# A change to a kernel

A Trainium2 kernel in Tile for eight cores. Each change is traced through the code before it is run; then its result is given, and at the end why.

## The inputs

From the reference program:

~~~python
kernel_name = 'mk_adj_preln_d4_adj_r2_d4028e'
~~~

The reference program's inputs, by name, type and shape, before any split over the cores:

~~~text
x: bfloat16 [3327, 256]
adj: bfloat16 [3327, 3327]
L0_gnn_W: bfloat16 [256, 256]
L0_gnn_a: bfloat16 [512, 1]
L0_gnn_wtrans: bfloat16 [512, 256]
L1_gnn_W: bfloat16 [256, 256]
L1_gnn_b: bfloat16 [256]
L2_gnn_weight: bfloat16 [256, 256]
L3_gnn_t: bfloat16 [1]
L3_gnn_weight: bfloat16 [256, 256]
~~~

## The kernel

This version passes the check below.

~~~python
from contextlib import ExitStack
from concourse import bass, mybir
from concourse.masks import make_identity
ALU = mybir.AluOpType
ACT = mybir.ActivationFunctionType
AX = mybir.AxisListType
BF = mybir.dt.bfloat16
F32 = mybir.dt.float32
I32 = mybir.dt.int32
N = 3327
D = 256
OWN = 416
NT = 4
SZ = [112, 112, 96, 96]
OFF = [0, 112, 224, 320]
KN = [7, 7, 6, 6]
K0 = [0, 7, 14, 20]
NK = 26
TAIL = 12
SH = 2
RING = 6
PW = 416 + SH
EPS = 1e-5
GROUPS = [list(range(8))]
def input_shard_spec():
    return {}
def kernel(tc, ins, outs):
    nc = tc.nc
    x, adj, out = ins["x"], ins["adj"], outs[0]
    with (
        tc.sbuf_pool(name="sb", bufs=1) as sb,
        tc.sbuf_pool(name="wk", bufs=2) as wk,
        tc.psum_pool(name="ps", bufs=1) as ps,
    ):
        def acc_tile(t, shape, dt, nm):
            return ps.tile(shape, dt, name=nm, tag=f"acc{t}")
        def z_tile(shape, dt, nm):
            return ps.tile(shape, dt, name=nm, tag="z", bufs=2)
        def m_tile(shape, dt, nm):
            return ps.tile(shape, dt, name=nm, tag="m", bufs=2)
        def load_rows(eng, pid, dst, src, f, t, between=None, body_=True, tail_=True):
            body = bass.AP(src, 0, [[NK * f, 128], [f, NK - 1], [1, f]])
            kn = KN[t] - (t == 3)
            rows = body[bass.ds(pid * 16, 16), K0[t]:K0[t] + kn, :].rearrange("p a f -> a p f")
            if body_:
                eng.dma_start(out=dst[0:16 * kn, t, 0:f], in_=rows)
            if t == 3 and tail_:
                tail = bass.AP(src, (NK - 1) * f, [[NK * f, 127], [1, f]])
                last = (pid * OWN + (OWN - 1)) % N
                eng.dma_start(out=dst[80:95, t, 0:f], in_=tail[bass.ds(pid * 16, 15), :])
                if between is not None:
                    between()
                eng.dma_start(out=dst[95:96, t, 0:f], in_=src[bass.ds(last, 1), :])
        front = ExitStack()
        front.enter_context(tc.manual_schedule())
        class Exchange:
            def __init__(self, dst, w):
                self.dst, self.w = dst, w
                self.es = ExitStack()
                self.cc = self.es.enter_context(tc.collective(replica_groups=GROUPS, shared_outs=[dst[:]], sems=NT))
                self.inc = [0] * NT
            def view(self, t):
                return self.dst[:, K0[t]:K0[t] + KN[t], 0:self.w]
            def send(self, t, src):
                self.inc[t] = self.cc.remote_dma_broadcast_einops(
                    self.view(t), src[:SZ[t], 0:self.w], remote_sem=self.cc.sems[t],
                    repeat="R (a p) f -> S (R p) a f", sizes={"p": 16})
            def wait(self, t):
                self.cc.wait_inc(self.cc.sems[t], self.inc[t], acquire=[self.view(t)])
            def close(self):
                self.es.close()
        W0 = sb.tile([128, 2, D], BF, name="W0")
        abc = sb.tile([128, 2, D], BF, name="abc")
        xin = sb.tile([128, NT, D], BF, name="xin")
        A = sb.tile([128, NT, 3328], BF, name="A")
        idf = sb.tile([128, 128], F32, name="idf")
        idb = sb.tile([128, 128], BF, name="idb")
        epst = sb.tile([128, 1], F32, name="epst")
        m1t = sb.tile([128, 1], F32, name="m1t")
        onesW = sb.tile([128, 34], BF, name="onesW")
        onesA, onesR = onesW[:, 2:34], onesW[:, 0:32]
        U2B = sb.tile([128, NK, 32], BF, name="U2B")
        c128 = sb.tile([128, 128], BF, name="c128")
        sel = sb.tile([128, 3], F32, name="sel")
        mv = sb.tile([128, NT, 2], F32, name="mv")
        wh1 = sb.tile([128, NT], F32, name="wh1")
        T = sb.tile([128, NK, OWN], BF, name="T")
        PM = sb.tile([128, 2 * NK + RING, PW], BF, name="PM")
        MP, MM = PM[:, 0:NK], PM[:, NK:2 * NK]
        PX = sb.tile([128, NK + RING, OWN], BF, name="PX")
        rxA = sb.tile([128, NK, D + 2], BF, name="rxA")
        rxB = sb.tile([128, NK, D], BF, name="rxB")
        hM = sb.tile([128, NK, D], BF, name="hM")
        warm = hM[:, 0:2, :].rearrange("p k f -> p (k f)")
        nc.vector.memset(warm, 0.0)
        nc.gpsimd.memset(A[:, 0, N:N + 1], 0.0)
        nc.vector.memset(A[64:128, 3, N:N + 1], 0.0)
        nc.scalar.dma_start(out=W0[:], in_=ins["L0_gnn_W"][:, :].rearrange("(b p) f -> p b f", p=128))
        nc.scalar.dma_start(out=abc[:], in_=ins["L0_gnn_a"][:, :].rearrange("(w f) o -> (o w) f", w=2).partition_broadcast(128))
        nc.scalar.preload_act_table_set("natural_log_exp_and_others")
        pid_s = nc.sync.partition_id()
        pid_a = nc.scalar.partition_id()
        pid_g = nc.gpsimd.partition_id()
        load_rows(nc.sync, pid_s, xin, x, D, 0)
        load_rows(nc.sync, pid_s, A, adj, N, 0)
        load_rows(nc.gpsimd, pid_g, xin, x, D, 1)
        make_identity(nc, idf[:])
        load_rows(nc.scalar, pid_a, xin, x, D, 2)
        load_rows(nc.scalar, pid_a, xin, x, D, 3)
        ex = Exchange(rxA, D + 2)
        def keep_warm(n, src, w):
            for _ in range(n):
                nc.tensor.matmul(w[:], lhsT=src[:, 0:128], rhs=src, start=True, stop=True)
        hot = acc_tile(3, [128, 416], F32, "warmup")
        keep_warm(7, warm[:, 0:416], hot)
        nc.vector.memset(c128[:], 1.0 / 128)
        nc.vector.memset(epst[:], EPS)
        nc.vector.memset(m1t[:], -1.0)
        nc.vector.memset(onesW[:], 0.0)
        nc.vector.memset(onesW[:, 2:3], 1.0)
        nc.vector.memset(mv[:], 1.0)
        nc.gpsimd.memset(wh1[:], 0.0)
        nc.gpsimd.memset(U2B[:], 0.0)
        nc.gpsimd.memset(MP[:, :, 0:1], 1.0)
        nc.gpsimd.memset(A[:, 1:3, N:N + 1], 0.0)
        for t in (1, 2):
            load_rows(nc.sync, pid_s, A, adj, N, t)
        load_rows(nc.sync, pid_s, A, adj, N, 3, body_=False)
        nc.gpsimd.memset(MP[:, :, 1:2], 0.0)
        nc.gpsimd.affine_select(out=MP[:, NK - 1, 0:1], in_=MP[:, NK - 1, 0:1], compare_op=ALU.is_ge, fill=0.0, base=126, pattern=[[0, 1]], channel_multiplier=-1)
        def cols(t):
            return slice(SH + OFF[t], SH + OFF[t] + SZ[t])
        trs = {}
        def transposes(t, tj, tag):
            s = SZ[t]
            At = A[:s, t, :].rearrange("i (P k) -> i k P", k=NK)
            alloc = {"z": z_tile, "m": m_tile}.get(tag) or (lambda *a: acc_tile(tag, *a))
            pt = alloc([128, KN[tj], s], BF, f"tr{t}_{tj}")
            for a in range(KN[tj]):
                nc.tensor.matmul(pt[:, a, :], lhsT=At[:, K0[tj] + a, :], rhs=idb[:s, :s], is_transpose=True, start=True, stop=True)
            trs[t, tj] = pt
        def evac(t, tj, act=False):
            dst = T[:, K0[tj]:K0[tj] + KN[tj], OFF[t]:OFF[t] + SZ[t]]
            if act:
                nc.scalar.copy(dst, trs[t, tj][:])
            else:
                nc.vector.tensor_copy(dst, trs[t, tj][:])
        def mask(t, tj, eng=None):
            ks = slice(K0[tj], K0[tj] + KN[tj])
            (eng or nc.vector).tensor_scalar(out=MP[:, ks, cols(t)], in0=T[:, ks, OFF[t]:OFF[t] + SZ[t]], scalar1=0.0, scalar2=None, op0=ALU.is_gt)
        def strip_sum(pd, c, first, final, ones, src):
            nc.tensor.matmul(pd[32 * c:32 * c + 32, :], lhsT=ones, rhs=src, start=first, stop=final, tile_position=(0, 32 * c), skip_group_check=True)
        def stat(t):
            st = wk.tile([128, 6], F32, name="st")
            nc.vector.bn_stats(out=st[:SZ[t]], in_=xin[:SZ[t], t, :])
            nc.vector.bn_aggr(out=mv[:SZ[t], t, :], in_=st[:SZ[t]])
        lnv = sb.tile([128, NT], F32, name="lnv")
        rstd = sb.tile([128, NT], F32, name="rstd")
        nmr = sb.tile([128, NT], F32, name="nmr")
        mine0 = sb.tile([128, NT, D + 2], BF, name="mine0")
        own2 = sb.tile([128, NT], F32, name="own2")
        wab = sb.tile([128, 2, D], F32, name="wab")
        def inv_std(p):
            nc.scalar.activation(out=lnv[:, p], in_=mv[:, p, 1], func=ACT.Ln, bias=epst[:])
            nc.scalar.activation(out=rstd[:, p], in_=lnv[:, p], func=ACT.Exp, scale=-0.5)
        def shift(p):
            nc.vector.scalar_tensor_tensor(out=nmr[:, p], in0=mv[:, p, 0], scalar=-1.0, in1=rstd[:, p], op0=ALU.mult, op1=ALU.mult)
        def h0(t):
            s = SZ[t]
            nc.scalar.activation(out=mine0[:s, t, 0:D], in_=xin[:s, t, :], func=ACT.Relu, scale=rstd[:s, t:t + 1], bias=nmr[:s, t:t + 1])
        def dot(t, w, out):
            s = SZ[t]
            junk = wk.tile([128, D], F32, name="junk")
            nc.vector.tensor_tensor_reduce(out=junk[:s], in0=mine0[:s, t, 0:D], in1=wab[:s, w, :], scale=1.0, scalar=0.0, op0=ALU.mult, op1=ALU.add, accum_out=out[:s, t:t + 1])
        def split(p, s):
            hi, lo = mine0[:s, p, D], mine0[:s, p, D + 1]
            nc.vector.tensor_copy(hi, own2[:s, p])
            nc.vector.tensor_tensor(out=lo, in0=own2[:s, p], in1=hi, op=ALU.subtract)
        LO, HI = slice(0, 2), slice(2, 4)
        nc.vector.tensor_copy(idb[:], idf[:])
        W0T = wk.tile([128, 2, D], BF, name="W0T", tag="junk")
        acb = wk.tile([128, 4, 128], BF, name="acb", tag="junk")
        pt0 = m_tile([128, 2, D], BF, "pt0")
        for ob in range(2):
            for ib in range(2):
                nc.tensor.matmul(pt0[:, ob, ib * 128:(ib + 1) * 128], lhsT=W0[:, ib, ob * 128:(ob + 1) * 128], rhs=idb[:], is_transpose=True, start=True, stop=True)
        pa = m_tile([128, 4, 128], F32, "pa")
        for w in range(2):
            for b in range(2):
                nc.tensor.matmul(pa[:, 2 * w + b, :], lhsT=abc[:, w, b * 128:(b + 1) * 128], rhs=c128[:], start=True, stop=True)
        keep_warm(3, warm[:, 0:416], hot)
        nc.vector.tensor_copy(W0T[:], pt0[:])
        nc.scalar.copy(acb[:], pa[:])
        pws = {}
        for w in (1, 0):
            pws[w] = m_tile([128, D], F32, "pw")
            for b in range(2):
                nc.tensor.matmul(pws[w][:], lhsT=acb[:, 2 * w + b, :], rhs=W0T[:, b, :], start=(b == 0), stop=(b == 1))
        pcw = z_tile([128, 2, 2], F32, "pcw")
        for ib in range(2):
            for w in range(2):
                for b in range(2):
                    nc.tensor.matmul(pcw[:, ib, w:w + 1], lhsT=W0T[:, b, ib * 128:(ib + 1) * 128], rhs=acb[:, 2 * w + b, 0:1], start=(b == 0), stop=(b == 1))
        wacb = sb.tile([128, 2, 2], BF, name="wacb")
        def norms():
            for w in range(2):
                for b in range(2):
                    wcol = wacb[:, b, w:w + 1]
                    nc.tensor.matmul(pn[:, w:w + 1], lhsT=wcol.to_broadcast([128, 128]), rhs=wcol, start=(w == 0 and b == 0), stop=(b == 1), skip_group_check=True)
        pn = z_tile([128, 2], F32, "pn")
        nrm = sb.tile([128, 2], F32, name="nrm")
        lim = sb.tile([128, 1], F32, name="lim")
        fast = sb.tile([128, 1], F32, name="fast")
        sc = sb.tile([128, 1], F32, name="sc")
        fl = sb.tile([1, 1], I32, name="fl")
        xr = sb.tile([128, NT, D], F32, name="xr")
        Wt = sb.tile([128, 4, D], BF, name="Wt")
        w1bc = sb.tile([128, OWN], F32, name="w1bc")
        rho = sb.tile([128, OWN], BF, name="rho")
        def own_scores(t):
            s = SZ[t]
            nc.tensor.matmul(pb[:, OFF[t]:OFF[t] + s], lhsT=wh1[:s, t:t + 1].to_broadcast([s, 128]), rhs=idf[:s, :s], start=True, stop=True)
        stat(0), stat(1)
        inv_std(LO)
        nc.scalar.copy(wab[:, 1, :], pws[1][:])
        shift(LO)
        nc.vector.tensor_copy(wacb[:], pcw[:])
        keep_warm(2, warm[:, 0:416], hot)
        norms()
        for tj in range(4):
            transposes(0, tj, tj)
        h0(0)
        nc.scalar.copy(wab[:, 0, :], pws[0][:])
        h0(1)
        stat(2)
        stat(3)
        dot(0, 1, own2)
        dot(1, 1, own2)
        inv_std(HI)
        shift(HI)
        split(slice(0, 1), 112)
        h0(2), h0(3)
        ex.send(0, mine0[:, 0])
        nc.gpsimd.memset(A[0:64, 3, N:N + 1], 0.0)
        load_rows(nc.sync, pid_s, A, adj, N, 3, tail_=False)
        evac(0, 0, True)
        transposes(1, 0, "z")
        evac(1, 0, True)
        transposes(1, 1, "z")
        dot(0, 0, wh1)
        dot(1, 0, wh1)
        pb = m_tile([128, OWN], F32, "pb")
        own_scores(0)
        own_scores(1)
        nc.vector.tensor_copy(nrm[:], pn[:])
        nc.vector.scalar_tensor_tensor(out=lim[:], in0=nrm[:, 0:1], scalar=0.64, in1=nrm[:, 1:2], op0=ALU.mult, op1=ALU.add)
        nc.vector.tensor_scalar(out=fast[:], in0=lim[:], scalar1=9.4, scalar2=None, op0=ALU.is_le)
        dot(2, 0, wh1)
        nc.vector.tensor_scalar(out=fl[:], in0=fast[0:1], scalar1=0.5, scalar2=None, op0=ALU.is_lt)
        nc.vector.tensor_scalar(out=sc[:], in0=fast[:], scalar1=-0.2, scalar2=None, op0=ALU.mult)
        dot(3, 0, wh1)
        own_scores(2)
        own_scores(3)
        dot(2, 1, own2)
        dot(3, 1, own2)
        split(slice(1, 2), 112)
        split(HI, 96)
        mask(0, 0, nc.gpsimd)
        ex.send(1, mine0[:, 1])
        ex.send(2, mine0[:, 2])
        ex.send(3, mine0[:, 3])
        nc.gpsimd.memset(Wt[:, 0, 0:2], 0.0)
        evac(0, 1, True)
        transposes(2, 0, 0)
        nc.scalar.activation(out=rho[:], in_=pb[:], func=ACT.Exp, scale=0.8)
        nc.scalar.copy(w1bc[:], pb[:])
        evac(0, 2, True)
        evac(0, 3, True)
        mask(1, 0)
        evac(2, 0)
        mask(2, 0)
        transposes(2, 1, "z")
        nc.vector.tensor_reduce(out=sel[:], in_=idf[:].rearrange("p (c m) -> p m c", m=32)[:, 0:3, :], axis=AX.X, op=ALU.add)
        mask(0, 1)
        for t in range(NT):
            ex.wait(t)
        ex.close()
        flag = nc.values_load(fl[0:1, 0:1], min_val=0, max_val=1)
        with tc.If(flag > 0):
            Ef = rxB[:].rearrange("p k f -> p (k f)").bitcast(F32)
            Xf = hM[:].rearrange("p k f -> p (k f)").bitcast(F32)
            X = Xf.rearrange("p (P k) -> p P k", k=NK)
            E3 = Ef.rearrange("p (k P) -> p k P", k=NK)
            wh2s = sb.tile([128, NK], F32, name="wh2s")
            ext = sb.tile([128, 2, NT], F32, name="ext")
            top = sb.tile([128, 2, NT], F32, name="top")
            nc.vector.tensor_tensor(out=wh2s[:], in0=rxA[:, :, D], in1=rxA[:, :, D + 1], op=ALU.add)
            nc.vector.tensor_tensor(out=E3, in0=idf[:].unsqueeze(1).to_broadcast([128, NK, 128]), in1=wh2s[:].unsqueeze(2).to_broadcast([128, NK, 128]), op=ALU.mult)
            for k in range(0, NK, 4):
                n = min(4, NK - k)
                pz = acc_tile(k // 4 % 2, [128, 4, 128], F32, "pz")
                nc.tensor.matmul(pz[:, 0:n, :].rearrange("p k P -> p (k P)"), lhsT=m1t[:].to_broadcast([128, 128]), rhs=Ef[:, 128 * k:128 * (k + n)], start=True, stop=True)
                nc.scalar.activation(out=X[:, :, k:k + n].rearrange("p P k -> p k P"), in_=pz[:, 0:n, :], func=ACT.Copy, scale=-1.0)
            nc.vector.memset(ext[:], 0.0)
            for t in range(NT):
                s = SZ[t]
                for w in range(2):
                    nc.vector.tensor_scalar(out=Ef[:s], in0=A[:s, t, :], scalar1=0.0, scalar2=1.0, op0=ALU.is_gt, op1=ALU.subtract)
                    nc.vector.scalar_tensor_tensor(out=Ef[:s], in0=Ef[:s], scalar=1e30, in1=Xf[:s], op0=ALU.mult, op1=(ALU.add, ALU.subtract)[w])
                    nc.vector.tensor_reduce(out=ext[:s, w, t:t + 1], in_=Ef[:s], axis=AX.X, op=ALU.max)
            for w in range(2):
                nc.vector.tensor_tensor(out=ext[:, w], in0=wh1[:], in1=ext[:, w], op=(ALU.add, ALU.subtract)[w])
                nc.vector.scalar_tensor_tensor(out=top[:, w], in0=ext[:, w], scalar=0.2, in1=ext[:, w], op0=ALU.mult, op1=ALU.max)
            pts = []
            for w in range(2):
                pt = acc_tile(2 + w, [128, OWN], F32, "pt")
                for t in range(NT):
                    s = SZ[t]
                    nc.tensor.matmul(pt[:, OFF[t]:OFF[t] + s], lhsT=top[:s, w, t:t + 1].to_broadcast([s, 128]), rhs=idf[:s, :s], start=True, stop=True)
                pts.append(pt)
            for k in range(0, NK, 8):
                n = min(8, NK - k)
                full = [128, n, OWN]
                Eg = Ef[:, 0:n * OWN].rearrange("p (k i) -> p k i", i=OWN)
                Xg = Xf[:, 0:n * OWN].rearrange("p (k i) -> p k i", i=OWN)
                nc.vector.tensor_tensor(out=Eg, in0=w1bc[:].unsqueeze(1).to_broadcast(full), in1=wh2s[:, k:k + n].unsqueeze(2).to_broadcast(full), op=ALU.add)
                nc.vector.scalar_tensor_tensor(out=Eg, in0=Eg, scalar=0.2, in1=Eg, op0=ALU.mult, op1=ALU.max)
                for w, dst in ((0, PX[:, k:k + n, :]), (1, MM[:, k:k + n, SH:])):
                    nc.vector.tensor_tensor(out=Xg, in0=Eg, in1=pts[w][:].unsqueeze(1).to_broadcast(full), op=ALU.subtract)
                    nc.vector.tensor_scalar(out=Xg, in0=Xg, scalar1=(1.0, -1.0)[w], scalar2=0.0, op0=ALU.mult, op1=ALU.min)
                    nc.scalar.activation(out=dst, in_=Xg, func=ACT.Exp)
        nc.sync.dma_start(out=Wt[:], in_=ins["L0_gnn_wtrans"][:, :].rearrange("(b p) f -> p b f", p=128))
        W1 = sb.tile([128, 2, D], BF, name="W1")
        nc.sync.dma_start(out=W1[:], in_=ins["L1_gnn_W"][:, :].rearrange("(b p) f -> p b f", p=128))
        W2r = sb.tile([128, 2, D], BF, name="W2r")
        nc.sync.dma_start(out=W2r[:], in_=ins["L2_gnn_weight"][:, :].rearrange("(b p) f -> p b f", p=128))
        W3 = sb.tile([128, 2, D], BF, name="W3")
        nc.sync.dma_start(out=W3[:], in_=ins["L3_gnn_weight"][:, :].rearrange("(b p) f -> p b f", p=128))
        b1 = sb.tile([128, D], BF, name="b1")
        nc.sync.dma_start(out=b1[:], in_=ins["L1_gnn_b"][:].unsqueeze(0).partition_broadcast(128))
        tsb = sb.tile([128, 1], BF, name="tsb")
        nc.sync.dma_start(out=tsb[:], in_=ins["L3_gnn_t"][:].unsqueeze(0).partition_broadcast(128))
        def spread(pd):
            ds = [wk.tile([128, 224], F32, name=f"ds{h}", bufs=1) for h in range(2)]
            nc.vector.tensor_copy(ds[0][:], pd[:, 0:224])
            nc.scalar.copy(ds[1][:, 0:192], pd[:, 224:OWN])
            return ds
        def to_columns(ds):
            pr = m_tile([128, NT, 3], F32, "pr")
            for t in range(NT):
                o = OFF[t] % 224
                nc.tensor.matmul(pr[:SZ[t], t, :], lhsT=ds[t // 2][:, o:o + SZ[t]], rhs=sel[:], start=True, stop=True)
            return pr
        def collect(pr, res):
            nc.vector.tensor_copy(res[:112, 0:2, :], pr[:112, 0:2, :])
            nc.vector.tensor_copy(res[:96, 2:4, :], pr[:96, 2:4, :])
        dsum = sb.tile([128, NT, 3], F32, name="dsum")
        dis = sb.tile([128, NT], F32, name="dis")
        lnd = sb.tile([128, NT], F32, name="lnd")
        neg = sb.tile([128, NT], F32, name="neg")
        rec = sb.tile([128, NT, 2], F32, name="rec")
        emp = sb.tile([128, NT], F32, name="emp")
        sg2 = sb.tile([128, 2, D], BF, name="sg2")
        W2 = sb.tile([128, 2, D], BF, name="W2")
        Wd = sb.tile([128, 2, D], BF, name="Wd")
        ts = sb.tile([128, 1], F32, name="ts")
        omt = sb.tile([128, 1], F32, name="omt")
        own1 = sb.tile([128, 16], F32, name="own1")
        cb = sb.tile([128, D], BF, name="cb")
        nc.gpsimd.memset(dsum[:], 1.0)
        accs = [acc_tile(t, [128, 4, SZ[t] + (SH if t == 0 else 0)], F32, f"y{t}") for t in range(NT)]
        Y0 = [SH, 0, 0, 0]
        def att(k, t):
            s = SZ[t]
            for sg, P, h in ((0, MP, rxA), (1, MM, hM)):
                lo = 0 if (t == 0 and sg == 0) else Y0[t]
                for b in range(2):
                    nc.tensor.matmul(accs[t][:, 2 * sg + b, lo:Y0[t] + s], lhsT=h[:, k, b * 128:(b + 1) * 128], rhs=P[:, k, SH + OFF[t] - Y0[t] + lo:SH + OFF[t] + s], start=(k == 0 and b == 0 and sg == 0), stop=(k == NK - 1), skip_group_check=True)
        wh2 = sb.tile([128, NK], F32, name="wh2")
        nw2 = sb.tile([128, NK], F32, name="nw2")
        v1 = sb.tile([128, NK], F32, name="v1")
        v2 = sb.tile([128, NK], F32, name="v2")
        u2 = sb.tile([128, NK], F32, name="u2")
        def factors(ks):
            nc.vector.tensor_tensor(out=wh2[:, ks], in0=rxA[:, ks, D], in1=rxA[:, ks, D + 1], op=ALU.add)
            nc.vector.tensor_scalar(out=nw2[:, ks], in0=wh2[:, ks], scalar1=-0.8, scalar2=None, op0=ALU.mult)
            nc.scalar.activation(out=u2[:, ks], in_=wh2[:, ks], func=ACT.Exp, scale=sc[:])
            nc.scalar.activation(out=v1[:, ks], in_=wh2[:, ks], func=ACT.Exp)
            nc.scalar.activation(out=v2[:, ks], in_=wh2[:, ks], func=ACT.Exp, scale=0.2)
        def sum_weights(ks):
            nc.gpsimd.tensor_copy(U2B[:, ks, 1], u2[:, ks])
        def scores(k0):
            for k in (k0, k0 + 1):
                nc.scalar.activation(out=PM[:, 2 * NK + k % RING, SH:], in_=w1bc[:], func=ACT.Exp, scale=-0.8, bias=nw2[:, k:k + 1])
        def scaled(k0):
            for k in (k0, k0 + 1):
                if k % 3 == 2 and k > 6:
                    nc.scalar.activation(out=hM[:, k, :], in_=rxA[:, k, 0:D], func=ACT.Copy, scale=u2[:, k:k + 1])
                else:
                    nc.gpsimd.tensor_scalar(out=hM[:, k, :], in0=rxA[:, k, 0:D], scalar1=u2[:, k:k + 1], scalar2=None, op0=ALU.mult)
        def positive(k):
            nc.vector.tensor_scalar(out=PX[:, NK + k % RING, :], in0=rho[:], scalar1=v1[:, k:k + 1], scalar2=v2[:, k:k + 1], op0=ALU.mult, op1=ALU.max)
        def row_sums(k0):
            for d in range(2):
                strip_sum(pdd, d, False, k0 == NK - 2, onesA, MP[:, k0 + d, SH:])
            for d in range(2):
                strip_sum(pdd, 2 + d, False, k0 == NK - 2, U2B[:, k0 + d, :], MM[:, k0 + d, SH:])
        def degrees(ks, lo=0, hi=OWN):
            for k in ks:
                strip_sum(pdd[:, lo:hi], k % 4, k < 4 and lo == 0, False, onesR, T[:, k, lo:hi])
        pdd = m_tile([128, OWN], F32, "pdd")
        keep_warm(10, T[:, 0, 0:D], pdd[:, 0:D])
        degrees(range(7), 0, OFF[3])
        transposes(3, 0, "m")
        late = {4: ((2, 1), (3, 1)), 10: ((3, 2),), 14: ((2, 3),), 16: ((3, 3),)}
        pool = {0: (1, 1), 6: (1, 2), 8: (2, 2), 12: (1, 3)}
        back = {0: ((1, 1), (2, 1)), 2: ((3, 1),), 4: ((1, 2),), 6: ((2, 2),), 8: ((3, 2),), 10: ((1, 3),), 12: ((2, 3),), 14: ((3, 3),)}
        forth = {0: ((1, 2),), 2: ((2, 2),), 4: ((3, 2),), 6: ((1, 3),), 8: ((2, 3),), 10: ((3, 3),)}
        sums = {2: (0, 2), 10: (4, 6, 8, 10), 16: (12, 14, 16), 22: (18, 20, 22)}
        def negative(k, n, lo=0, hi=OWN):
            slot = k % RING
            nc.vector.tensor_tensor(out=MM[:, k:k + n, SH + lo:SH + hi], in0=PM[:, bass.ds(flag * (k - NK - slot) + (2 * NK + slot), n), SH + lo:SH + hi], in1=MP[:, k:k + n, SH + lo:SH + hi], op=ALU.min)
        def masked(k, n, lo=0, hi=OWN):
            slot = k % RING
            nc.vector.tensor_tensor(out=MP[:, k:k + n, SH + lo:SH + hi], in0=PX[:, bass.ds(flag * (k - NK - slot) + (NK + slot), n), lo:hi], in1=MP[:, k:k + n, SH + lo:SH + hi], op=ALU.mult)
        factors(slice(0, 7))
        mask(0, 2)
        mask(0, 3)
        scores(0)
        positive(0), positive(1)
        scaled(0)
        sum_weights(slice(0, 7))
        evac(3, 0, True)
        for k0 in range(0, NK, 2):
            if k0 == 0:
                for k in (0, 1):
                    negative(k, 1, 0, OFF[3])
                    masked(k, 1, 0, OFF[3])
                    for t in range(3):
                        att(k, t)
                mask(3, 0)
                negative(0, 2, OFF[3])
                masked(0, 2, OFF[3])
            else:
                negative(k0, 2)
            if k0 == 2:
                masked(k0, 2)
            if k0 + 2 < NK:
                scores(k0 + 2)
                scaled(k0 + 2)
                positive(k0 + 2), positive(k0 + 3)
            if k0 > 2:
                masked(k0, 2)
            if k0 == 2:
                factors(slice(7, NK))
                sum_weights(slice(7, NK))
            for t, tj in late.get(k0, ()):
                mask(t, tj)
            for p in back.get(k0, ()):
                evac(*p, True)
            if k0 in pool:
                mask(*pool[k0], nc.gpsimd)
            if k0 == NK - 2:
                row_sums(k0)
                ds = spread(pdd)
                for t in range(2):
                    att(k0, t), att(k0 + 1, t)
                continue
            for k in (k0, k0 + 1):
                for t in (3,) if k0 == 0 else range(NT if k0 < NK - TAIL else 2):
                    att(k, t)
            if k0 == 0:
                degrees(range(7), OFF[3], OWN)
                transposes(3, 1, "m")
            for k in sums.get(k0, ()):
                row_sums(k)
            for p in forth.get(k0, ()):
                transposes(*p, "z")
            if k0 == 10:
                degrees(range(7, 19))
            if k0 == 16:
                degrees(range(19, NK))
            if k0 == 22:
                nc.scalar.mul(Wt[:, 2:4, :], Wt[:, 2:4, :], -1.0)
                nc.scalar.activation(out=sg2[:], in_=W2r[:], func=ACT.Sign)
        nc.gpsimd.tensor_tensor(out=Wd[:], in0=Wt[:, 0:2, :], in1=Wt[:, 2:4, :], op=ALU.add)
        def less1(t):
            nc.gpsimd.tensor_scalar(out=xr[:SZ[t], t, :], in0=xin[:SZ[t], t, :], scalar1=1.0, scalar2=None, op0=ALU.subtract)
        less1(0)
        less1(1)
        def stats(t):
            s = SZ[t]
            st = wk.tile([128, 6], F32, name="st")
            nc.vector.bn_stats(out=st[:s], in_=xr[:s, t, :])
            nc.vector.bn_aggr(out=mv[:s, t, :], in_=st[:s])
        def inv_norm(t, bias):
            s = SZ[t]
            lv = wk.tile([128, 2], F32, name="lv", bufs=4)
            nc.scalar.activation(out=lv[:s, 0:1], in_=mv[:s, t, 1:2], func=ACT.Ln, bias=epst[:s])
            kw = {} if bias is None else {"bias": bias}
            nc.scalar.activation(out=lv[:s, 1:2], in_=lv[:s, 0:1], func=ACT.Exp, scale=-0.5, **kw)
            return lv[:s, 1:2]
        def centre(t, eng):
            s = SZ[t]
            q = wk.tile([128, D], F32, name="q")
            eng.tensor_scalar(out=q[:s], in0=xr[:s, t, :], scalar1=mv[:s, t, 0:1], scalar2=0.0, op0=ALU.subtract, op1=ALU.max)
            return q
        def scale_to(t, q, r, dst):
            nc.vector.tensor_scalar(out=dst, in0=q[:SZ[t]], scalar1=r, scalar2=None, op0=ALU.mult)
        def outgoing(nm):
            return wk.tile([128, D], BF, name=nm, tag="mine", bufs=8)
        class Layer:
            def __init__(self, nm, rx, adjT=T, apart=False):
                self.adjT, self.apart = adjT, apart
                self.ac = []
                for t in range(NT):
                    a = acc_tile(t, [128, 2, 112], F32, f"{nm}{t}")
                    b = m_tile([128, 112], F32, f"{nm}{t}b") if apart and t == 3 else a[:, 1]
                    self.ac.append((a[:, 0], b, a))
                self.rx, self.seen, self.yt = rx, set(), {}
            def passes(self, tj, *tiles, halves=((0, 1),), part=slice(None)):
                for ti in tiles:
                    s = SZ[ti]
                    for bs in halves:
                        for k in range(K0[tj], K0[tj] + KN[tj])[part]:
                            for b in bs:
                                bank = ti, b if self.ac[ti][1].tensor is not self.ac[ti][0].tensor else 0
                                nc.tensor.matmul(self.ac[ti][b][:, :s], lhsT=self.rx[:, k, b * 128:(b + 1) * 128], rhs=self.adjT[:, k, OFF[ti]:OFF[ti] + s], start=(bank not in self.seen), stop=(k == NK - 1), skip_group_check=True)
                                self.seen.add(bank)
            def take(self, t):
                s = SZ[t]
                if self.apart and t == 3:
                    ya = wk.tile([128, 112], BF, name="ya")
                    yb = wk.tile([128, 112], BF, name="yb")
                    nc.scalar.copy(ya[:, :s], self.ac[t][0][:, :s])
                    nc.vector.tensor_copy(yb[:, :s], self.ac[t][1][:, :s])
                    self.yt[t] = ya, yb
                else:
                    yt = wk.tile([128, 4, 112], BF, name="yt")
                    nc.scalar.copy(yt[:, 0:2, :s], self.ac[t][2][:, :, :s])
                    self.yt[t] = yt[:, 0], yt[:, 1]
            def project(self, t, W):
                s = SZ[t]
                z = z_tile([128, D], F32, "z")
                for b in range(2):
                    nc.tensor.matmul(z[:s, :], lhsT=self.yt[t][b][:, :s], rhs=W[:, b, :], start=(b == 0), stop=(b == 1))
                return z
        zs, yts, us, ezs, lvs, dgs, sts, qs = {}, {}, {}, {}, {}, {}, {}, {}
        def tail0(t, ks):
            for k in ks:
                att(k, t)
        def take0(t):
            s, y0 = SZ[t], Y0[t]
            yt = wk.tile([128, 4, 112], BF, name="yt")
            if t == 0:
                nc.scalar.copy(yt[:, 2:4, :s], accs[t][:, 2:4, y0:y0 + s])
                nc.vector.tensor_copy(yt[:, 0:2, :s], accs[t][:, 0:2, y0:y0 + s])
            else:
                nc.scalar.copy(yt[:, :, :s], accs[t][:, :, y0:y0 + s])
            yts[t] = yt
        def project0(t):
            s, yt = SZ[t], yts[t]
            z = z_tile([128, 2, D], F32, "z0")
            for sg in (1, 0):
                for b in range(2):
                    nc.tensor.matmul(z[:s, sg, :], lhsT=yt[:, 2 * sg + b, :s], rhs=Wt[:, 2 * sg + b, :], start=(b == 0 and sg == 1), stop=(b == 1 and sg == 1), skip_group_check=True)
            zs[t] = z
        def add_mean(t):
            s = SZ[t]
            nc.tensor.matmul(zs[t][:s, 0, :], lhsT=dgs[t][:s, :s], rhs=cb[:s, :], start=False, stop=True, skip_group_check=True)
        def shift0(t):
            s = SZ[t]
            u = wk.tile([128, D], F32, name="u", tag="u")
            nc.scalar.activation(out=u[:s], in_=zs[t][:s, 0, :], func=ACT.Identity, scale=rec[:s, t, 0:1], bias=1.0)
            us[t] = u
        def weigh0(t):
            s = SZ[t]
            nc.vector.scalar_tensor_tensor(out=us[t][:s], in0=zs[t][:s, 1, :], scalar=rec[:s, t, 1:2], in1=us[t][:s], op0=ALU.mult, op1=ALU.add)
        def exp0(t):
            s = SZ[t]
            ez = wk.tile([128, D], F32, name="ez")
            nc.scalar.activation(out=ez[:s], in_=us[t][:s], func=ACT.Exp, bias=m1t[:s])
            ezs[t] = ez
        def elu0(t):
            s, u = SZ[t], us[t]
            nc.vector.scalar_tensor_tensor(out=u[:s], in0=ezs[t][:s], scalar=1.0, in1=u[:s], op0=ALU.min, op1=ALU.max)
        def add0(t):
            s, u = SZ[t], us[t]
            nc.vector.tensor_tensor(out=xr[:s, t, :], in0=u[:s], in1=xr[:s, t, :], op=ALU.add)
        def bn0(t):
            sts[t] = wk.tile([128, 6], F32, name="st")
            nc.vector.bn_stats(out=sts[t][:SZ[t]], in_=xr[:SZ[t], t, :])
        def aggr0(t):
            s = SZ[t]
            nc.vector.bn_aggr(out=mv[:s, t, :], in_=sts[t][:s])
        def inv0(t):
            s = SZ[t]
            lvs[t] = inv_norm(t, lnd[:s, t:t + 1])
        def centre0(t):
            qs[t] = centre(t, nc.vector)
        def final0(t):
            m = outgoing("mine1")
            if t == 1:
                nc.scalar.activation(out=m[:SZ[t], :], in_=qs[t][:SZ[t]], func=ACT.Copy, scale=lvs[t])
            else:
                scale_to(t, qs[t], lvs[t], m[:SZ[t], :])
            ex.send(t, m)
        ex = Exchange(rxB, D)
        hm = wk.tile([128, 2], BF, name="hm")
        nc.vector.tensor_scalar(out=hm[:], in0=accs[0][:, 0:2, 0], scalar1=1.0 / N, scalar2=None, op0=ALU.mult)
        tail = [range(k, k + 4) for k in range(NK - TAIL, NK, 4)]
        take0(0)
        prd = to_columns(ds)
        pc = m_tile([128, D], F32, "pc")
        for b in range(2):
            nc.tensor.matmul(pc[:], lhsT=hm[:, b:b + 1].to_broadcast([128, 128]), rhs=Wd[:, b, :], start=(b == 0), stop=(b == 1))
        nc.scalar.copy(cb[:], pc[:])
        project0(0)
        tail0(2, tail[0][:2])
        collect(prd, dsum)
        nc.vector.tensor_scalar(out=emp[:], in0=dsum[:, :, 0], scalar1=0.0, scalar2=None, op0=ALU.is_equal)
        nc.vector.scalar_tensor_tensor(out=rec[:], in0=dsum[:, :, 0:2], scalar=0.0, in1=dsum[:, :, 0:2], op0=ALU.is_equal, op1=ALU.add)
        for t in range(NT):
            s = SZ[t]
            dgs[t] = wk.tile([128, 112], BF, name="dg", bufs=4)
            (nc.gpsimd if t else nc.vector).tensor_scalar(out=dgs[t][:s, :s], in0=idb[:s, :s], scalar1=emp[:s, t:t + 1], scalar2=None, op0=ALU.mult)
        less1(2)
        less1(3)
        nc.gpsimd.tensor_copy(ts[:], tsb[:])
        nc.gpsimd.tensor_scalar(out=omt[:], in0=ts[:], scalar1=-1.0, scalar2=1.0, op0=ALU.mult, op1=ALU.add)
        nc.gpsimd.tensor_scalar(out=own1[:], in0=idf[:, bass.ds(pid_g * 16, 16)], scalar1=omt[:], scalar2=None, op0=ALU.mult)
        nc.vector.reciprocal(rec[:], rec[:])
        take0(1)
        add_mean(0)
        tail0(2, tail[0][2:])
        tail0(2, tail[1])
        project0(1)
        shift0(0)
        nc.vector.tensor_scalar(out=lnd[:], in0=dsum[:, :, 2], scalar1=1e-30, scalar2=None, op0=ALU.max)
        nc.vector.tensor_scalar(out=neg[:], in0=dsum[:, :, 2], scalar1=0.0, scalar2=-1e30, op0=ALU.is_le, op1=ALU.mult)
        weigh0(0)
        add_mean(1)
        tail0(2, tail[2])
        exp0(0)
        shift0(1)
        nc.scalar.activation(out=lnd[:], in_=lnd[:], func=ACT.Ln)
        elu0(0)
        add0(0)
        bn0(0)
        aggr0(0)
        weigh0(1)
        nc.vector.scalar_tensor_tensor(out=lnd[:], in0=lnd[:], scalar=-0.5, in1=neg[:], op0=ALU.mult, op1=ALU.add)
        take0(2)
        tail0(3, tail[0])
        tail0(3, tail[1])
        inv0(0)
        exp0(1)
        centre0(0)
        final0(0)
        elu0(1)
        add0(1)
        project0(2)
        add_mean(2)
        tail0(3, tail[2])
        shift0(2)
        weigh0(2)
        take0(3)
        exp0(2)
        bn0(1)
        aggr0(1)
        inv0(1)
        elu0(2)
        centre0(1)
        add0(2)
        pw2 = m_tile([128, 2, D], BF, "pw2")
        for ob in range(2):
            for db in range(2):
                nc.tensor.matmul(pw2[:, db, ob * 128:(ob + 1) * 128], lhsT=sg2[:, ob, db * 128:(db + 1) * 128], rhs=idb[:], is_transpose=True, start=True, stop=True)
        project0(3)
        add_mean(3)
        shift0(3)
        final0(1)
        bn0(2)
        aggr0(2)
        inv0(2)
        weigh0(3)
        centre0(2)
        exp0(3)
        ex.wait(0)
        a1 = Layer("a1", rxB)
        a1.passes(0, 0)
        final0(2)
        elu0(3)
        add0(3)
        bn0(3)
        aggr0(3)
        inv0(3)
        centre0(3)
        final0(3)
        nc.scalar.activation(out=dis[:], in_=lnd[:], func=ACT.Exp)
        nc.scalar.copy(W2[:], pw2[:])
        for t in range(1, NT):
            ex.wait(t)
        ex.close()
        ex1 = Exchange(rxA, D)
        def finish1(t):
            s = SZ[t]
            z = a1.project(t, W1)
            zz = wk.tile([128, D], F32, name="zz", tag="u")
            nc.vector.scalar_tensor_tensor(out=zz[:s], in0=z[:s], scalar=dis[:s, t:t + 1], in1=b1[:s], op0=ALU.mult, op1=ALU.add)
            total = wk.tile([128, 1], F32, name="total")
            nc.vector.scalar_tensor_tensor(out=xr[:s, t, :], in0=zz[:s], scalar=0.0, in1=xr[:s, t, :], op0=ALU.max, op1=ALU.add, accum_out=total[:s])
            m = outgoing("mine2")
            nc.vector.tensor_scalar(out=m[:s, :], in0=xr[:s, t, :], scalar1=float(D), scalar2=total[:s], op0=ALU.mult, op1=ALU.is_gt)
            ex1.send(t, m)
        a1.passes(0, 1, 2, 3)
        a1.passes(1, 0, 1, 2)
        a1.passes(2, 0, 1)
        a1.passes(1, 3, part=slice(0, 2))
        a1.passes(3, 0)
        a1.take(0)
        a1.passes(3, 1)
        finish1(0)
        a1.take(1)
        a1.passes(2, 2)
        finish1(1)
        a1.passes(1, 3, part=slice(2, 7))
        a1.passes(3, 2)
        a1.take(2)
        a1.passes(2, 3)
        finish1(2)
        a1.passes(3, 3)
        a1.take(3)
        ex1.wait(0)
        a2 = Layer("a2", rxA)
        a2.passes(0, 0)
        finish1(3)
        for t in range(1, NT):
            ex1.wait(t)
        ex1.close()
        ex2 = Exchange(rxB, D)
        TI = PX[:, 0:NK]
        for t in range(NT):
            ks = slice(K0[t], K0[t] + KN[t])
            nc.vector.tensor_scalar(out=TI[:, ks, :], in0=T[:, ks, :], scalar1=ts[:], scalar2=None, op0=ALU.mult)
        diag = bass.AP(PX.tensor, TI.offset, [list(TI.ap[0]), [OWN + 16, NK], [1, 16]])
        nc.vector.tensor_tensor(out=diag, in0=diag, in1=own1[:].unsqueeze(1).to_broadcast([128, NK, 16]), op=ALU.add)
        def finish2(t):
            s = SZ[t]
            z = a2.project(t, W2)
            nc.vector.scalar_tensor_tensor(out=xr[:s, t, :], in0=z[:s], scalar=0.0, in1=xr[:s, t, :], op0=ALU.max, op1=ALU.add)
            stats(t)
        def send2(t):
            m = outgoing("mine3")
            r = inv_norm(t, None)
            scale_to(t, centre(t, nc.vector), r, m[:SZ[t], :])
            ex2.send(t, m)
        a2.passes(0, 1)
        a2.passes(1, 0, 1)
        a2.passes(2, 0, 1)
        a2.passes(0, 2)
        a2.passes(3, 0)
        a2.take(0)
        a2.passes(3, 1)
        finish2(0)
        a2.take(1)
        send2(0)
        a2.passes(1, 2)
        finish2(1)
        a2.passes(2, 2)
        a2.passes(3, 2)
        a2.take(2)
        send2(1)
        a2.passes(0, 3)
        finish2(2)
        a2.passes(1, 3)
        a2.passes(2, 3)
        a2.passes(3, 3)
        a2.take(3)
        send2(2)
        ex2.wait(0)
        a3 = Layer("a3", rxB, TI, True)
        a3.passes(0, 0)
        finish2(3)
        send2(3)
        for t in range(1, NT):
            ex2.wait(t)
        ex2.close()
        ex3 = Exchange(rxA, D)
        def finish3(t):
            s = SZ[t]
            z = a3.project(t, W3)
            m = outgoing("mine4")
            nc.vector.tensor_tensor(out=m[:s, :], in0=z[:s], in1=xr[:s, t, :], op=ALU.add)
            ex3.send(t, m)
        a3.passes(1, 0)
        a3.passes(0, 1)
        a3.passes(1, 1)
        a3.passes(2, 0, 1)
        a3.passes(3, 0)
        a3.take(0)
        a3.passes(3, 1)
        finish3(0)
        a3.take(1)
        a3.passes(0, 2)
        finish3(1)
        for tj in range(1, 4):
            a3.passes(tj, 2)
        a3.take(2)
        a3.passes(0, 3)
        finish3(2)
        for b in range(2):
            for tj in range(1, 4):
                a3.passes(tj, 3, halves=((b,),))
        a3.take(3)
        finish3(3)
        for t in range(NT):
            ex3.wait(t)
        ex3.close()
        body = bass.AP(out, 0, [[NK * D, 128], [D, NK - 1], [1, D]])
        for t in range(NT):
            kn = KN[t] - (t == 3)
            (nc.gpsimd if t == 2 else nc.sync).dma_start(out=body[:, K0[t]:K0[t] + kn, :], in_=rxA[:, K0[t]:K0[t] + kn, 0:D])
        tail = bass.AP(out, (NK - 1) * D, [[NK * D, 127], [1, D]])
        nc.sync.dma_start(out=tail, in_=rxA[:127, NK - 1, 0:D])
        front.close()
~~~

## The check

Each version is built for the chip and then run in the instruction-level simulator with its race detector on. The run must end, and the outputs must be finite and agree with the reference within bounds. A version can fail by a data race, a semaphore race, a deadlock, NaN or inf, wrong values, a read of memory that it has not written, or a refusal by the build. The simulator fills memory that was never written with NaN and refuses most reads of bytes that still belong to an earlier tile. Tile gives a tile its slot at its first write; tiles of one tag take their slots in the order in which the code first writes them, while other ready work may be reordered; a deadlock over slots is found when the kernel is built. The race detector takes semaphore waits and drains, with what follows from them, as order. Queue order serves between TensorE's matmuls and transposes, except in the row-tile case below; on another engine it does not order a compute instruction's write after an earlier compute instruction's read, whatever the distance. It also counts as data races, when nothing orders them, two engines on one PSUM bank and 32-partition quadrant, reads included; two matmuls from different row tiles of one tiling mode into one bank and quadrant; and two Pool instructions in which different Q7 cores both read or both write the same 16 partitions, the cores being counted from each operand's start partition. A wait on an engine's compute instruction covers its earlier compute instructions. Most reads of SBUF or PSUM bytes last written under another tensor's name are refused, padding included.

## Change 1, to the kernel above

~~~diff
--- before.py
+++ after.py
@@ -275,13 +275,7 @@
         nc.scalar.activation(out=rho[:], in_=pb[:], func=ACT.Exp, scale=0.8)
         nc.scalar.copy(w1bc[:], pb[:])
         evac(0, 2, True)
-        evac(0, 3, True)
         mask(1, 0)
-        evac(2, 0)
-        mask(2, 0)
-        transposes(2, 1, "z")
-        nc.vector.tensor_reduce(out=sel[:], in_=idf[:].rearrange("p (c m) -> p m c", m=32)[:, 0:3, :], axis=AX.X, op=ALU.add)
-        mask(0, 1)
         for t in range(NT):
             ex.wait(t)
         ex.close()
@@ -409,10 +403,14 @@
             for k in ks:
                 strip_sum(pdd[:, lo:hi], k % 4, k < 4 and lo == 0, False, onesR, T[:, k, lo:hi])
         pdd = m_tile([128, OWN], F32, "pdd")
-        keep_warm(10, T[:, 0, 0:D], pdd[:, 0:D])
+        factors(slice(0, 7))
+        evac(2, 0)
+        mask(2, 0)
+        keep_warm(6, rxA[:, 0, 0:D], pdd[:, 0:D])
+        transposes(2, 1, "z")
         degrees(range(7), 0, OFF[3])
         transposes(3, 0, "m")
-        late = {4: ((2, 1), (3, 1)), 10: ((3, 2),), 14: ((2, 3),), 16: ((3, 3),)}
+        late = {0: ((0, 1),), 4: ((2, 1), (3, 1)), 10: ((3, 2),), 12: ((0, 2),), 14: ((2, 3),), 16: ((3, 3),), 18: ((0, 3),)}
         pool = {0: (1, 1), 6: (1, 2), 8: (2, 2), 12: (1, 3)}
         back = {0: ((1, 1), (2, 1)), 2: ((3, 1),), 4: ((1, 2),), 6: ((2, 2),), 8: ((3, 2),), 10: ((1, 3),), 12: ((2, 3),), 14: ((3, 3),)}
         forth = {0: ((1, 2),), 2: ((2, 2),), 4: ((3, 2),), 6: ((1, 3),), 8: ((2, 3),), 10: ((3, 3),)}
@@ -423,13 +421,12 @@
         def masked(k, n, lo=0, hi=OWN):
             slot = k % RING
             nc.vector.tensor_tensor(out=MP[:, k:k + n, SH + lo:SH + hi], in0=PX[:, bass.ds(flag * (k - NK - slot) + (NK + slot), n), lo:hi], in1=MP[:, k:k + n, SH + lo:SH + hi], op=ALU.mult)
-        factors(slice(0, 7))
-        mask(0, 2)
-        mask(0, 3)
         scores(0)
         positive(0), positive(1)
         scaled(0)
+        nc.vector.tensor_reduce(out=sel[:], in_=idf[:].rearrange("p (c m) -> p m c", m=32)[:, 0:3, :], axis=AX.X, op=ALU.add)
         sum_weights(slice(0, 7))
+        evac(0, 3, True)
         evac(3, 0, True)
         for k0 in range(0, NK, 2):
             if k0 == 0:
~~~

### Trace

1. Hunks in order.
- Front section, before `ex.wait`: `evac(0, 3, True)`, `evac(2, 0)`, `mask(2, 0)`, `transposes(2, 1, "z")`, the `sel` reduce and `mask(0, 1)` go. Touches T, MP, PSUM tags acc3, acc0, z.
- After `pdd = m_tile(...)`: `factors(slice(0, 7))`, `evac(2, 0)`, `mask(2, 0)`, six warm matmuls on `rxA[:, 0, 0:D]` instead of ten on T, then `transposes(2, 1, "z")`.
- `late` gains (0,1) at 0, (0,2) at 12, (0,3) at 18.
- Old `factors`, `mask(0, 2)`, `mask(0, 3)` go; `sel` and `evac(0, 3, True)` land after `scaled(0)`.

2. Delayed masks. Does any `negative` read MP columns 2..113 before the mask writes them? Block 1 is k 7..13: first read is `negative(6, 2)`, and the mask sits in trip 0. Block 2 is k 14..19: the mask is in trip 12 after `negative(12, 2)` (k 12, 13) and `masked(12, 2)`; first read is trip 14. Block 3 is k 20..25: the mask is in trip 18, whose pair is 18, 19; first read is trip 20. `row_sums` entries stay at or below their trip. All masks read T written by `evac(0, tj)` earlier in the code. MP is in time.

3. Warm matmuls. Source `rxA[:, 0, 0:D]` is k=0, in view 0, columns 0..255 of 258, received under `rxA` and acquired by `ex.wait(0)`. Legal as lhsT [128,128] and rhs [128,256] BF. They write `pdd[:, 0:D]`, which `degrees` later opens: for k<4 and lo==0 strips 0..3 start afresh. `stop=True` does not keep bits. The later range(7) at lo=320 uses start False on columns 320..415; those bits were cleared by the strip starts, so the first write there overwrites.

4. `factors(0:7)` earlier: reads rxA columns D, D+1 after the waits, and `sc` from the front. u2, v1, v2 have no earlier reader. `sel` first read is in `to_columns`, after the loop. Both are supplied.

5. Tags z and m. z goes pcw, pn, tr1_0, tr1_1, tr2_1 with two slots; tr2_1 needs tr1_0, emptied by `evac(1, 0, True)` before the waits. No z tile is in the If. m: pb then pdd, then tr3_0 in pb's slot; pb is read by `rho` and `w1bc` earlier. T for `degrees(range(7), 0, 320)` covers t=0,1,2, with `evac(2, 0)` above it. Those hold.

6. Tags acc0 and acc3, `bufs=1` pool. What holds acc0 at the If? `transposes(0, tj, tj)` gave acc0 to tr0_0, emptied by `evac(0, 0, True)`. `transposes(2, 0, 0)` still stands before the waits, so tr2_0 is now in acc0. Its reader, `evac(2, 0)`, has moved behind `pdd = ...`. Between the two stands `with tc.If(flag > 0)`, where `pz = acc_tile(k // 4 % 2, ...)` with k=0 asks for tag acc0 and its first matmul writes it.

7. So pz of k=0 needs the one acc0 slot, and tr2_0 gives it up only after its last accessor, `evac(2, 0)`, which is written after the whole If. The If is a discrete unit, and its work cannot be interleaved with outside work. Whether the branch is taken at run time does not matter: the body is traced and given slots at build.

8. The same in acc3: tr0_3 sits in acc3, and `evac(0, 3, True)` now stands after `scaled(0)`. Inside the If, `acc_tile(2 + w, ...)` with w=1 writes acc3. acc2 is free: `evac(0, 2, True)` stayed in front. acc1 is free through `evac(0, 1, True)`. Two slots are therefore asked for in the If while their old tiles wait for readers behind it.

9. Could a scheduler lift `evac(2, 0)` over the If as ready work? The kernel enters `tc.manual_schedule()` at `front`, closed only at the last line, so the written order is presumably kept. `evac(0, 3, True)` on ScalarE also follows the If's own ScalarE `activation` calls. The lift would be needed for both; the printed code gives nothing that asks for it.

10. Weighing. Masks, factors, warm matmuls and the z and m tags trace clean. The one fault found is the cycle pz (acc0) → release of tr2_0 → `evac(2, 0)` → after the If, doubled by acc3. It lies in the slot allocation, so the forecast is that it is met at build as a deadlock, ahead of any simulation. The remaining doubt is only a reorder across the If.

Verdict before the run: it deadlocks (chance of passing: 6 in 100).

### Result

The version deadlocked.

~~~text
concourse.bass_interp.DeadlockException: Deadlock detected!
Tile pz_381 (needed by I-375, BassTileConditionalBlock from kernel.py::283) is waiting for a slot of tag 'acc0' of pool 'ps' (bufs=1); all of that tag's slots are held by tr2_0_345.
If the tiles on a line above must be live at the same time, raise bufs= for their tag or give some of them another tag.
Core 0, ins I-473, InstDMACopy from kernel.py::326 deadlocked waiting for instruction I-375, BassTileConditionalBlock from kernel.py::283 to start in instruction I-473
Core 0, ins I-475, InstDMACopy from kernel.py::328 deadlocked waiting for instruction I-473, InstDMACopy from kernel.py::326 to start in instruction I-475
Core 0, ins I-477, InstDMACopy from kernel.py::330 deadlocked waiting for instruction I-475, InstDMACopy from kernel.py::328 to start in instruction I-477
Core 0, ins I-479, InstDMACopy from kernel.py::332 deadlocked waiting for instruction I-477, InstDMACopy from kernel.py::330 to start in instruction I-479
Core 0, ins I-481, InstDMACopy from kernel.py::334 deadlocked waiting for instruction I-479, InstDMACopy from kernel.py::332 to start in instruction I-481
Core 0, ins I-483, InstDMACopy from kernel.py::336 deadlocked waiting for instruction I-481, InstDMACopy from kernel.py::334 to start in instruction I-483
Core 0, ins I-497, InstMemset from kernel.py::364 deadlocked waiting for instruction I-375, BassTileConditionalBlock from kernel.py::283 to start in instruction I-497
Core 0, ins I-508, InstTensorTensor from kernel.py::379 deadlocked waiting for instruction I-375, BassTileConditionalBlock from kernel.py::283 to start in instruction I-508
Core 0, ins I-509, InstTensorScalarPtr from kernel.py::380 deadlocked waiting for instruction I-508, InstTensorTensor from kernel.py::379 to complete in instruction I-509
Core 0, ins I-510, InstActivation from kernel.py::381 deadlocked waiting for instruction I-508, 
~~~

## Trying a fix

Steps 6 to 8 found it: `pz_381`, needed by conditional block I-375, waits for `acc0` (bufs=1), held by `tr2_0_345`. `acc3` is the same slip. The repair can give the block tags already emptied, `acc1` and `acc2`, keeping both deferred evacuations.

~~~diff
--- before.py
+++ after.py
@@ -293,5 +293,5 @@
             for k in range(0, NK, 4):
                 n = min(4, NK - k)
-                pz = acc_tile(k // 4 % 2, [128, 4, 128], F32, "pz")
+                pz = acc_tile(1 + k // 4 % 2, [128, 4, 128], F32, "pz")
                 nc.tensor.matmul(pz[:, 0:n, :].rearrange("p k P -> p (k P)"), lhsT=m1t[:].to_broadcast([128, 128]), rhs=Ef[:, 128 * k:128 * (k + n)], start=True, stop=True)
                 nc.scalar.activation(out=X[:, :, k:k + n].rearrange("p P k -> p k P"), in_=pz[:, 0:n, :], func=ACT.Copy, scale=-1.0)
@@ -308,5 +308,5 @@
             pts = []
             for w in range(2):
-                pt = acc_tile(2 + w, [128, OWN], F32, "pt")
+                pt = acc_tile(1 + w, [128, OWN], F32, "pt")
                 for t in range(NT):
                     s = SZ[t]
~~~

The block now asks only for `acc1` and `acc2`, whose `tr0_1` and `tr0_2` are evacuated before it. `tr2_0` and `tr0_3` may outlive it; their evacuations precede the first `att` writes of `y0` and `y3`. New is the `pt` tiles reusing slots of `pz`, but every `pz` is read by then, and `pz` already reuses its own tags. Each tile still fits one bank. A fault hidden among the later masks remains possible, though their reads trace in order. Chance of passing: 88 in 100.

The patched version passed the check.

The run confirms that the two renamed tags together remove the deadlock and that no other fault shows in the check; the patched version was not run on a chip. The patch cures the fault for the check and keeps the whole change. It gives up the separation inside the If: each `pt` now takes a slot that `pz` used. No version was run with the `pz` hunk and without the `pt` hunk, so the need for the second rests on the trace. Both hunks change only the If's body, and nothing printed says whether the run took that branch.

## Why change 1 failed

The deciding rule, that a slot returns only after its tile's last accessor while a conditional block waits as a unit for the slots its body needs, comes from the code and the message. In the kernel before the change both `evac(2, 0)` and `evac(0, 3, True)` stood ahead of the If, so `acc0` and `acc3` were empty when its body asked for them.

On a chip. The build stops while the instructions are being ordered, so no program exists and nothing reaches a chip.

The trace in hindsight. The forecast was right; steps 6 and 7 decided it. Step 5 leaves out pn: tr1_1 is still unread where tr2_1 is first written, so tr2_1 gets one of the two slots only once tr1_0 and pn have both been read. `evac(1, 0, True)` and the `nrm` copy do that before the waits, so its conclusion that tag z is clean stands. The words on `stop=True` in step 3 should read that the flag changes no bits: they stay set until the starts of the strips clear them.

Step 9 rested on a guess, that the written order is "presumably kept"; the deadlock settles that nothing lifted `evac(2, 0)` over the If. The second hold in step 8, tr0_3 in `acc3`, is not named in the printed part of the message and was not run alone. The patched version does not have it, since neither `pz` nor `pt` asks for `acc3` or `acc0`.

To carry over. When a change moves a pool tile's last use behind a Tile `If`, list the tags that the If body allocates, taken branch or not, and check that the tiles still waiting for a use behind the If leave each of those tags the slots that the body needs.
